# Seeding the reuse semaphores of the edge, max and node phases so that their waits start above zero

A Trainium2 kernel in raw Bass, reviewed for correctness before it was run.

## The reference

~~~python
import numpy as np
import jax
import jax.numpy as jnp
def _softmax(x, axis=-1):
    return jax.nn.softmax(x, axis=axis)
def _gelu(x):
    return jax.nn.gelu(x, approximate=True)
def _silu(x):
    return jax.nn.silu(x)
def _sigmoid(x):
    return jax.nn.sigmoid(x)
def _layernorm(x, axis=-1, eps=1e-05):
    m = jnp.mean(x, axis=axis, keepdims=True)
    v = jnp.var(x, axis=axis, keepdims=True)
    return (x - m) / jnp.sqrt(v + eps)
def _scatter_add(tgt, idx, src, axis=0):
    return tgt.at[idx].add(src)
def _segment_sum(src, seg, n):
    return jax.ops.segment_sum(src, seg, n)
kernel_name = 'mk_gnn_resnorm_d4_gnn_r32_164522'
def setup_inputs(seed: int=0):
    np.random.seed(seed)
    _w = jnp.asarray
    def _rec_inputs():
        import jax
        import jax.numpy as jnp
        _gk = jax.random.key(seed)
        x = -0.000125 + 0.9999 * jax.random.normal(jax.random.fold_in(_gk, 1), (4096, 256), jnp.float32)
        src = jax.random.randint(jax.random.fold_in(_gk, 2), (65536,), 0, 4096, jnp.int32)
        dst = jnp.minimum((4096 * jax.random.uniform(jax.random.fold_in(_gk, 3), (65536,)) ** 2.0).astype(jnp.int32), 131071)
        _o = jnp.argsort(dst, stable=True)
        src = src[_o]
        dst = dst[_o]
        edge_attr_16 = 0.000241658 + 0.999772 * jax.random.normal(jax.random.fold_in(_gk, 12), (65536, 16), jnp.float32)
        edge_weight = jax.random.uniform(jax.random.fold_in(_gk, 14), (65536,), jnp.float32, 0.0, 1)
        return (x, src, dst, edge_attr_16, edge_weight)
    x, src, dst, edge_attr_16, edge_weight = _rec_inputs()
    def _L0_gnn_setup():
        import jax, jax.numpy as jnp
        import numpy as np
        N = 4096
        E = 16384
        G = 128
        D = 256
        L = 5
        FE = 16
        EPS = 1e-05
        key = jax.random.key(seed)
        ks = jax.random.split(key, 24)
        s = 0.05
        x = jax.random.normal(ks[0], (N, D), jnp.float32)
        edge_index = jax.random.randint(ks[1], (2, E), 0, N, jnp.int32)
        edge_attr = jax.random.normal(ks[2], (E, FE), jnp.float32)
        batch = jnp.repeat(jnp.arange(G, dtype=jnp.int32), N // G)
        We = jax.random.normal(ks[3], (L, FE, D), jnp.float32) * s
        be = jnp.zeros((L, D), jnp.float32)
        W1 = jax.random.normal(ks[4], (L, D, 2 * D), jnp.float32) * s
        b1 = jnp.zeros((L, 2 * D), jnp.float32)
        W2 = jax.random.normal(ks[5], (L, 2 * D, D), jnp.float32) * s
        b2 = jnp.zeros((L, D), jnp.float32)
        bn_g = jnp.ones((L, D), jnp.float32)
        bn_b = jnp.zeros((L, D), jnp.float32)
        bn_m = jax.random.normal(ks[6], (L, D), jnp.float32) * 0.1
        bn_v = jax.random.uniform(ks[7], (L, D), jnp.float32, 0.5, 1.5)
        Wv1 = jax.random.normal(ks[8], (L - 1, D, D), jnp.float32) * s
        bv1 = jnp.zeros((L - 1, D), jnp.float32)
        vn_g = jnp.ones((L - 1, D), jnp.float32)
        vn_b = jnp.zeros((L - 1, D), jnp.float32)
        vn_m = jax.random.normal(ks[9], (L - 1, D), jnp.float32) * 0.1
        vn_v = jax.random.uniform(ks[10], (L - 1, D), jnp.float32, 0.5, 1.5)
        Wv2 = jax.random.normal(ks[11], (L - 1, D, D), jnp.float32) * s
        bv2 = jnp.zeros((L - 1, D), jnp.float32)
        vn_emb0 = jnp.zeros((D,), jnp.float32)
        return dict(x=x, edge_index=edge_index, edge_attr=edge_attr, batch=batch, vn_emb0=vn_emb0, We=We, be=be, W1=W1, b1=b1, W2=W2, b2=b2, bn_g=bn_g, bn_b=bn_b, bn_m=bn_m, bn_v=bn_v, Wv1=Wv1, bv1=bv1, vn_g=vn_g, vn_b=vn_b, vn_m=vn_m, vn_v=vn_v, Wv2=Wv2, bv2=bv2)
    _L0_gnn_all = _L0_gnn_setup()
    _L0_gnn_in = {k: v for k, v in _L0_gnn_all.items() if k in ('vn_emb0', 'We', 'be', 'W1', 'b1', 'W2', 'b2', 'bn_g', 'bn_b', 'bn_m', 'bn_v', 'Wv1', 'bv1', 'vn_g', 'vn_b', 'vn_m', 'vn_v', 'Wv2', 'bv2')}
    del _L0_gnn_all
    def _L1_gnn_setup():
        import jax, jax.numpy as jnp
        import numpy as np
        N, E, C = (50000, 25000, 256)
        EPS = 1e-05
        key = jax.random.key(seed)
        ks = jax.random.split(key, 6)
        s = 1.0 / np.sqrt(C)
        return {'x': jax.random.normal(ks[0], (N, C), jnp.float32), 'edge_weight': jax.random.uniform(ks[1], (E,), jnp.float32), 'W_rel': jax.random.normal(ks[2], (C, C), jnp.float32) * s, 'b_rel': jnp.zeros((C,), jnp.float32), 'W_root': jax.random.normal(ks[3], (C, C), jnp.float32) * s, 'gamma': jnp.ones((C,), jnp.float32), 'beta': jnp.zeros((C,), jnp.float32), 'edge_index': jax.random.randint(ks[4], (2, E), 0, N, jnp.int32), 'batch': jnp.zeros((N,), jnp.int32)}
    _L1_gnn_all = _L1_gnn_setup()
    _L1_gnn_in = {k: v for k, v in _L1_gnn_all.items() if k in ('W_rel', 'b_rel', 'W_root', 'gamma', 'beta')}
    del _L1_gnn_all
    def _L2_gnn_setup():
        import jax, jax.numpy as jnp
        import numpy as np
        N = 50000
        E = 25000
        IN = 256
        H = 8
        C = 32
        NEG_SLOPE = 0.2
        key = jax.random.key(seed)
        k0, k1, k2, k3, k4 = jax.random.split(key, 5)
        x = jax.random.normal(k0, (N, IN), jnp.float32)
        edge_index = jax.random.randint(k1, (2, E), 0, N, dtype=jnp.int64)
        W = jax.random.normal(k2, (IN, H * C), jnp.float32) / np.sqrt(IN).astype(np.float32)
        att_src = jax.random.normal(k3, (H, C), jnp.float32) * 0.1
        att_dst = jax.random.normal(k4, (H, C), jnp.float32) * 0.1
        bias = jnp.zeros((H * C,), jnp.float32)
        return {'x': x, 'edge_index': edge_index, 'W': W, 'att_src': att_src, 'att_dst': att_dst, 'bias': bias}
    _L2_gnn_all = _L2_gnn_setup()
    _L2_gnn_in = {k: v for k, v in _L2_gnn_all.items() if k in ('W', 'att_src', 'att_dst', 'bias')}
    del _L2_gnn_all
    def _L3_gnn_setup():
        import jax, jax.numpy as jnp
        import numpy as np
        N_NODES = 50000
        def _gcn_conv(h, src, dst, norm, W, b, n_nodes):
            h = h @ W
            msg = h[src] * norm[:, None]
            out = jax.ops.segment_sum(msg, dst, num_segments=n_nodes)
            return out + b
        key = jax.random.key(seed)
        ks = jax.random.split(key, 9)
        d = 256
        E = 25000
        inp = {'x': jax.random.normal(ks[0], (N_NODES, d), dtype=jnp.float32), 'edge_index': jax.random.randint(ks[1], (2, E), 0, N_NODES, dtype=jnp.int64)}
        scale = 1.0 / np.sqrt(d)
        for i in range(3):
            inp[f'W{i + 1}'] = jax.random.normal(ks[2 + 2 * i], (d, d), dtype=jnp.float32) * scale
            inp[f'b{i + 1}'] = jnp.zeros((d,), dtype=jnp.float32)
        return inp
    _L3_gnn_all = _L3_gnn_setup()
    _L3_gnn_in = {k: v for k, v in _L3_gnn_all.items() if k in ('W1', 'b1', 'W2', 'b2', 'W3', 'b3')}
    del _L3_gnn_all
    return {'x': x, 'src': src, 'dst': dst, 'edge_attr_16': edge_attr_16, 'edge_weight': edge_weight, 'L0_gnn_vn_emb0': _L0_gnn_in['vn_emb0'], 'L0_gnn_We': _L0_gnn_in['We'], 'L0_gnn_be': _L0_gnn_in['be'], 'L0_gnn_W1': _L0_gnn_in['W1'], 'L0_gnn_b1': _L0_gnn_in['b1'], 'L0_gnn_W2': _L0_gnn_in['W2'], 'L0_gnn_b2': _L0_gnn_in['b2'], 'L0_gnn_bn_g': _L0_gnn_in['bn_g'], 'L0_gnn_bn_b': _L0_gnn_in['bn_b'], 'L0_gnn_bn_m': _L0_gnn_in['bn_m'], 'L0_gnn_bn_v': _L0_gnn_in['bn_v'], 'L0_gnn_Wv1': _L0_gnn_in['Wv1'], 'L0_gnn_bv1': _L0_gnn_in['bv1'], 'L0_gnn_vn_g': _L0_gnn_in['vn_g'], 'L0_gnn_vn_b': _L0_gnn_in['vn_b'], 'L0_gnn_vn_m': _L0_gnn_in['vn_m'], 'L0_gnn_vn_v': _L0_gnn_in['vn_v'], 'L0_gnn_Wv2': _L0_gnn_in['Wv2'], 'L0_gnn_bv2': _L0_gnn_in['bv2'], 'L1_gnn_W_rel': _L1_gnn_in['W_rel'], 'L1_gnn_b_rel': _L1_gnn_in['b_rel'], 'L1_gnn_W_root': _L1_gnn_in['W_root'], 'L1_gnn_gamma': _L1_gnn_in['gamma'], 'L1_gnn_beta': _L1_gnn_in['beta'], 'L2_gnn_W': _L2_gnn_in['W'], 'L2_gnn_att_src': _L2_gnn_in['att_src'], 'L2_gnn_att_dst': _L2_gnn_in['att_dst'], 'L2_gnn_bias': _L2_gnn_in['bias'], 'L3_gnn_W1': _L3_gnn_in['W1'], 'L3_gnn_b1': _L3_gnn_in['b1'], 'L3_gnn_W2': _L3_gnn_in['W2'], 'L3_gnn_b2': _L3_gnn_in['b2'], 'L3_gnn_W3': _L3_gnn_in['W3'], 'L3_gnn_b3': _L3_gnn_in['b3']}
def reference(x, src, dst, edge_attr_16, edge_weight, L0_gnn_vn_emb0, L0_gnn_We, L0_gnn_be, L0_gnn_W1, L0_gnn_b1, L0_gnn_W2, L0_gnn_b2, L0_gnn_bn_g, L0_gnn_bn_b, L0_gnn_bn_m, L0_gnn_bn_v, L0_gnn_Wv1, L0_gnn_bv1, L0_gnn_vn_g, L0_gnn_vn_b, L0_gnn_vn_m, L0_gnn_vn_v, L0_gnn_Wv2, L0_gnn_bv2, L1_gnn_W_rel, L1_gnn_b_rel, L1_gnn_W_root, L1_gnn_gamma, L1_gnn_beta, L2_gnn_W, L2_gnn_att_src, L2_gnn_att_dst, L2_gnn_bias, L3_gnn_W1, L3_gnn_b1, L3_gnn_W2, L3_gnn_b2, L3_gnn_W3, L3_gnn_b3):
    import jax
    import jax.numpy as jnp
    def _L0_gnn_ref(x, edge_index, edge_attr, batch, vn_emb0, We, be, W1, b1, W2, b2, bn_g, bn_b, bn_m, bn_v, Wv1, bv1, vn_g, vn_b, vn_m, vn_v, Wv2, bv2):
        import jax, jax.numpy as jnp
        import numpy as np
        N = 4096
        E = 16384
        G = 128
        D = 256
        L = 5
        FE = 16
        EPS = 1e-05
        src, dst = (edge_index[0], edge_index[1])
        vn = jnp.tile(vn_emb0[None, :], (G, 1))
        h = x
        for l in range(L):
            h_in = h + vn[batch]
            emsg = jax.nn.relu(h_in[src] + edge_attr @ We[l] + be[l])
            agg = jax.ops.segment_sum(emsg, dst, num_segments=N)
            t = h_in + agg
            t = jax.nn.relu(t @ W1[l] + b1[l]) @ W2[l] + b2[l]
            t = (t - bn_m[l]) * (bn_g[l] * jax.lax.rsqrt(bn_v[l] + EPS)) + bn_b[l]
            if l < L - 1:
                t = jax.nn.relu(t)
            h = t + h_in
            if l < L - 1:
                vt = jax.ops.segment_sum(h_in, batch, num_segments=G) + vn
                z = vt @ Wv1[l] + bv1[l]
                z = (z - vn_m[l]) * (vn_g[l] * jax.lax.rsqrt(vn_v[l] + EPS)) + vn_b[l]
                z = jax.nn.relu(z) @ Wv2[l] + bv2[l]
                vn = vn + z
        return h
    def _L1_gnn_ref(x, edge_weight, W_rel, b_rel, W_root, gamma, beta, edge_index, batch):
        import jax, jax.numpy as jnp
        import numpy as np
        N, E, C = (50000, 25000, 256)
        EPS = 1e-05
        src, dst = (edge_index[0], edge_index[1])
        msg = x[src] * edge_weight[:, None]
        agg = jax.ops.segment_sum(msg, dst, num_segments=x.shape[0])
        out = agg @ W_rel.T + b_rel + x @ W_root.T
        mean = out.mean(axis=0)
        var = out.var(axis=0)
        out = (out - mean) * jax.lax.rsqrt(var + EPS) * gamma + beta
        out = jax.nn.relu(out)
        out = jax.nn.relu(out + x)
        return out
    def _L2_gnn_ref(x, edge_index, W, att_src, att_dst, bias):
        import jax, jax.numpy as jnp
        import numpy as np
        N = 50000
        E = 25000
        IN = 256
        H = 8
        C = 32
        NEG_SLOPE = 0.2
        n = x.shape[0]
        loops = jnp.arange(n, dtype=edge_index.dtype)
        ei = jnp.concatenate([edge_index, jnp.stack([loops, loops], axis=0)], axis=1)
        src, dst = (ei[0], ei[1])
        h = (x @ W).reshape(n, H, C)
        a_src = jnp.sum(h * att_src, axis=-1)
        a_dst = jnp.sum(h * att_dst, axis=-1)
        alpha = jax.nn.leaky_relu(a_src[src] + a_dst[dst], NEG_SLOPE)
        amax = jax.ops.segment_max(alpha, dst, num_segments=n)
        amax = jnp.where(jnp.isfinite(amax), amax, 0.0)
        ex = jnp.exp(alpha - amax[dst])
        denom = jax.ops.segment_sum(ex, dst, num_segments=n)
        coef = ex / (denom[dst] + 1e-16)
        msg = h[src] * coef[:, :, None]
        out = jax.ops.segment_sum(msg, dst, num_segments=n)
        return out.reshape(n, H * C) + bias
    def _L3_gnn_ref(x, edge_index, W1, b1, W2, b2, W3, b3):
        import jax, jax.numpy as jnp
        import numpy as np
        N_NODES = 50000
        def _gcn_conv(h, src, dst, norm, W, b, n_nodes):
            h = h @ W
            msg = h[src] * norm[:, None]
            out = jax.ops.segment_sum(msg, dst, num_segments=n_nodes)
            return out + b
        n = x.shape[0]
        loop = jnp.arange(n, dtype=edge_index.dtype)
        src = jnp.concatenate([edge_index[0], loop])
        dst = jnp.concatenate([edge_index[1], loop])
        deg = jax.ops.segment_sum(jnp.ones_like(dst, dtype=x.dtype), dst, num_segments=n)
        dinv = jnp.where(deg > 0, jax.lax.rsqrt(deg), 0.0)
        norm = dinv[src] * dinv[dst]
        h = _gcn_conv(x, src, dst, norm, W1, b1, n)
        h = jax.nn.relu(h)
        h = _gcn_conv(h, src, dst, norm, W2, b2, n)
        h = jax.nn.relu(h)
        h = _gcn_conv(h, src, dst, norm, W3, b3, n)
        return h
    edge_index = jnp.stack([src, dst])
    batch0 = jnp.zeros((4096,), jnp.int32)
    x = _layernorm(x + _L0_gnn_ref(x, edge_index, edge_attr_16, batch0, L0_gnn_vn_emb0, L0_gnn_We, L0_gnn_be, L0_gnn_W1, L0_gnn_b1, L0_gnn_W2, L0_gnn_b2, L0_gnn_bn_g, L0_gnn_bn_b, L0_gnn_bn_m, L0_gnn_bn_v, L0_gnn_Wv1, L0_gnn_bv1, L0_gnn_vn_g, L0_gnn_vn_b, L0_gnn_vn_m, L0_gnn_vn_v, L0_gnn_Wv2, L0_gnn_bv2), axis=-1)
    x = _layernorm(x + _L1_gnn_ref(x, edge_weight, L1_gnn_W_rel, L1_gnn_b_rel, L1_gnn_W_root, L1_gnn_gamma, L1_gnn_beta, edge_index, batch0), axis=-1)
    x = _layernorm(x + _L2_gnn_ref(x, edge_index, L2_gnn_W, L2_gnn_att_src, L2_gnn_att_dst, L2_gnn_bias), axis=-1)
    x = _layernorm(x + _L3_gnn_ref(x, edge_index, L3_gnn_W1, L3_gnn_b1, L3_gnn_W2, L3_gnn_b2, L3_gnn_W3, L3_gnn_b3), axis=-1)
    return x
_drawn_inputs = setup_inputs
def setup_inputs(seed=0):
    import zlib
    import numpy as np
    out = dict(_drawn_inputs(seed))
    spreads = {'L0_gnn_vn_emb0': (0.0, 0.1),
     'L0_gnn_be': (0.0, 0.8),
     'L0_gnn_b1': (0.0, 0.8),
     'L0_gnn_b2': (0.0, 0.8),
     'L0_gnn_bn_g': (1.0, 0.2),
     'L0_gnn_bn_b': (0.0, 0.8),
     'L0_gnn_bv1': (0.0, 0.8),
     'L0_gnn_vn_g': (1.0, 0.2),
     'L0_gnn_vn_b': (0.0, 0.8),
     'L0_gnn_bv2': (0.0, 0.8),
     'L1_gnn_b_rel': (0.0, 0.8),
     'L1_gnn_gamma': (1.0, 0.566),
     'L1_gnn_beta': (0.0, 0.1),
     'L2_gnn_bias': (0.0, 0.1),
     'L3_gnn_b1': (0.0, 0.1),
     'L3_gnn_b2': (0.0, 0.1),
     'L3_gnn_b3': (0.0, 0.1)}
    factors = {'edge_attr_16': 8.0,
     'edge_weight': 2.668,
     'L0_gnn_We': 8.0,
     'L0_gnn_bn_m': 8.0,
     'L0_gnn_vn_m': 8.0,
     'L1_gnn_W_root': 5.554,
     'L2_gnn_att_src': 4.32,
     'L2_gnn_att_dst': 8.0}
    for name, (base, spread) in spreads.items():
        noise = np.random.default_rng([zlib.crc32(name.encode()), seed]).standard_normal(out[name].shape)
        drawn = base * np.exp(spread * noise) if base else spread * noise
        out[name] = jnp.asarray(drawn.astype(out[name].dtype))
    for name, factor in factors.items():
        out[name] = (out[name] * factor).astype(out[name].dtype)
    return out
~~~

## The kernel before

This version passed the check below.

Parts that the change does not touch are left out, as marked.

~~~python
import numpy as np
import concourse.bass as bass
from concourse import mybir
from contextlib import ExitStack
F32 = mybir.dt.float32
I32 = mybir.dt.int32
ALU = mybir.AluOpType
ACT = mybir.ActivationFunctionType
AX = mybir.AxisListType
P = 128
N = 4096
D = 256
E = 65536
FE = 16
L = 5
DH = 2 * D
HEADS = 8
C = D // HEADS
NB = N // P
NT = E // P
U = 8
NO = NT // U
NG = NO // 2
RING = 2 * U
GW = D + HEADS
AW = D + HEADS + 1
RW = AW + 3
EPS = 1e-5
BIG = 1e38
PLAIN, MESSAGE, WEIGHTED, ATTEND = range(4)
DVE, PE = mybir.EngineType.DVE, mybir.EngineType.PE
def build(nc, x, src, dst, edge_attr, edge_weight, vn_emb0, We, be, W1, b1, W2, b2, bn_g, bn_b, bn_m, bn_v,
# ... lines 33 to 35 left out
    with ctx:
        def sb(name, shape, dt=F32):
            return ctx.enter_context(nc.sbuf_tensor(name, shape, dt))
        def pb(name, shape):
            return ctx.enter_context(nc.psum_tensor(name, shape, F32))
        def sem(name):
            return ctx.enter_context(nc.semaphore(name))
        node_table = nc.dram_tensor("node_table", [N, D], F32, kind="Internal").ap()
        att_table = nc.dram_tensor("att_table", [N, GW], F32, kind="Internal").ap()
        score_table = nc.dram_tensor("score_table", [N, HEADS], F32, kind="Internal").ap()
        target_table = nc.dram_tensor("target_table", [N, 2 * HEADS], F32, kind="Internal").ap()
        range_scratch = nc.dram_tensor("range_scratch", [NO, 2], I32, kind="Internal").ap()
        H = sb("H", [P, NB * D])
        AGG = sb("AGG", [P, NB * AW])
        EAT = sb("EAT", [P, NO * P])
        Y = EAT
# ... lines 52 to 54 left out
        S = sb("S", [P, U, P])
# ... lines 56 to 102 left out
        al = sb("al", [P, U, HEADS])
        cand = sb("cand", [P, U, HEADS])
        cmax = sb("cmax", [P, HEADS])
        psE = pb("psE", [P, 4 * 512])
        psA = pb("psA", [P, 512])
        psT = pb("psT", [P, 512])
        psO = pb("psO", [P, 512])
        psV = pb("psV", [P, 512])
        gathered = [sem(f"gathered{q}") for q in range(RING)]
        gathered_d = [sem(f"gathered_d{q}") for q in range(RING)]
        octet_free = sem("octet_free")
        onehot_ready = sem("onehot_ready")
        onehot_used = sem("onehot_used")
        unit_added = sem("unit_added")
        enc_staged = sem("enc_staged")
        encoded = sem("encoded")
        pre_added = sem("pre_added")
        message = sem("message")
        logits = sem("logits")
        exps = sem("exps")
        weighed = sem("weighed")
        d16_ready = sem("d16_ready")
        scoresT = sem("scoresT")
        runs_ready = sem("runs_ready")
        runsT = sem("runsT")
        picks_ready = sem("picks_ready")
        t_in = sem("t_in")
        t_done = sem("t_done")
        t_copied = sem("t_copied")
        hid_done = sem("hid_done")
        hid_relu = sem("hid_relu")
        o_done = sem("o_done")
        o_used = sem("o_used")
        tab_ready = sem("tab_ready")
        stored = [sem("stored0"), sem("stored1")]
        stored_s = [sem("stored_s0"), sem("stored_s1")]
        par = sem("par")
        sq = sem("sq")
        sqp = sem("sqp")
        loads_seen = sem("loads_seen")
        nd = nc.vector.alloc_register("units_dve")
        npe = nc.tensor.alloc_register("units_pe")
        def flat(ap):
            return ap.rearrange("p a b -> p (a b)")
        def copied(o, i):
            return nc.vector.tensor_scalar(o, i, 1.0, None, ALU.mult)
        def row_bcast(ap):
            return ap.partition_broadcast(P)
        def span_of(eng, h):
            lo = eng.value_load(span_row[0:1, bass.ds(2 * h, 1)], min_val=0, max_val=NB - 1)
            cnt = eng.value_load(span_row[0:1, bass.ds(2 * h + 1, 1)], min_val=1, max_val=NB)
            return lo, cnt
        def edge_pass(kind, k, l=0, loads=None):
            width = AW if kind == ATTEND else D
            gw = GW if kind == ATTEND else D
            table = att_table if kind == ATTEND else node_table
            with nc.Block() as block:
                @block.sync
                def _(sp):
                    if loads:
                        loads(sp)
                @block.gpsimd
                def _(pool):
                    with pool.Fori(0, NG) as i:
                        for half in range(2):
                            r = slice(U * half, U * half + U)
                            cols = bass.ds(RING * i + U * half, U)
                            pool.wait_ge(octet_free, NO * k + 2 * i + 1 + half)
                            nc.gpsimd.tensor_copy(idx[:, r], src_i[:, cols])
                            if kind == ATTEND:
                                nc.gpsimd.tensor_copy(idx_d[:, r], dst_i[:, cols])
                            pool.drain()
                            for q in range(U * half, U * half + U):
                                nc.gpsimd.indirect_dma_start(
                                    ring[:, q, 0:gw], None, table,
                                    bass.IndirectOffsetOnAxis(ap=idx[:, q:q + 1], axis=0)).then_inc(gathered[q], 16)
                                if kind == ATTEND:
                                    nc.gpsimd.indirect_dma_start(
                                        gt[:, q, :], None, target_table,
                                        bass.IndirectOffsetOnAxis(ap=idx_d[:, q:q + 1], axis=0)
                                    ).then_inc(gathered_d[q], 16)
                @block.tensor
                def _(pe):
                    with pe.Fori(0, NG) as i:
                        for half in range(2):
                            o = NO * l + 2 * i + half
                            if kind == MESSAGE:
                                pe.wait_ge(enc_staged, o + 1)
                                pe.wait_ge(pre_added, U * o)
                                for g in range(U // 2):
                                    nc.tensor.matmul(psE[:, 512 * g:512 * g + 512], el[:, half, :],
                                                     WeBig[:, 512 * g:512 * g + 512],
                                                     start=True, stop=True).then_inc(encoded, 1)
                            _, cnt = span_of(pe, 2 * i + half)
                            with pe.Fori(0, cnt) as _j:
                                c = pe.snap(npe)
                                pe.wait_ge(unit_added, c)
                                for u in range(U):
                                    q = U * half + u
                                    if kind == MESSAGE:
                                        pe.wait_ge(message, U * o + u + 1)
                                    elif kind == ATTEND:
                                        pe.wait_ge(weighed, U * (2 * i + half) + u + 1)
                                    else:
                                        pe.wait_ge(gathered[q], 16 * (NG * k + i + 1))
                                    pe.wait_ge(onehot_ready, c + u + 1)
                                    mm = nc.tensor.matmul(psA[:, 0:width], S[:, u, :], ring[:, q, 0:width],
                                                          start=(u == 0), stop=(u == U - 1))
                                    mm.then_inc(onehot_used, 1)
                                pe.reg_add(npe, npe, U)
                            pe.drain().then_inc(octet_free, 1)
                @block.scalar
                def _(act):
                    if kind == MESSAGE:
                        with act.Fori(0, NG) as i:
                            for half in range(2):
                                o = NO * l + 2 * i + half
                                act.wait_ge(encoded, U + 4 * (o - 1))
                                nc.scalar.copy(el[:, half, :], EAT[:, bass.ds((2 * i + half) * P, P)]
                                               ).then_inc(enc_staged, 1)
                                for u in range(U):
                                    q = U * half + u
                                    act.wait_ge(pre_added, U * o + u + 1)
                                    nc.scalar.activation(ring[:, q, 0:D], ring[:, q, 0:D], ACT.Relu
                                                         ).then_inc(message, 1)
                    if kind == ATTEND:
                        with act.Fori(0, NG) as i:
                            for half in range(2):
                                act.wait_ge(logits, 2 * i + half + 1)
                                nc.scalar.activation(ring[:, U * half:U * half + U, D:GW], al[:, :, :], ACT.Exp
                                                     ).then_inc(exps, 1)
                @block.vector
                def _(dve):
                    nc.vector.memset(AGG[:, :], 0.0)
                    dve.drain()
                    with dve.Fori(0, NG) as i:
                        for half in range(2):
                            h = 2 * i + half
                            o = NO * l + h
                            if kind == MESSAGE:
                                for u in range(U):
                                    q = U * half + u
                                    dve.wait_ge(gathered[q], 16 * (NG * k + i + 1))
                                    dve.wait_ge(encoded, 4 * o + u // 2 + 1 + U)
                                    nc.vector.tensor_tensor(ring[:, q, 0:D], ring[:, q, 0:D],
                                                            psE[:, D * u:D * u + D], ALU.add).then_inc(pre_added, 1)
                            if kind == ATTEND:
                                for u in range(U):
                                    q = U * half + u
                                    dve.wait_ge(gathered[q], 16 * (NG * k + i + 1))
                                    dve.wait_ge(gathered_d[q], 16 * (i + 1))
                                r = slice(U * half, U * half + U)
                                nc.vector.tensor_tensor(al[:, :, :], ring[:, r, D:GW], gt[:, r, 0:HEADS], ALU.add)
                                dve.drain()
                                nc.vector.scalar_tensor_tensor(al[:, :, :], al[:, :, :], 0.2, al[:, :, :],
                                                               ALU.mult, ALU.max)
                                dve.drain()
                                nc.vector.tensor_tensor(al[:, :, :], al[:, :, :], gt[:, r, HEADS:2 * HEADS],
                                                        ALU.subtract).then_inc(logits, 1)
                                dve.wait_ge(exps, h + 1)
                                for u in range(U):
                                    q = U * half + u
                                    hv = ring[:, q, 0:D].rearrange("p (h c) -> p h c", h=HEADS)
                                    nc.vector.tensor_tensor(
                                        hv, hv, ring[:, q, D:GW].unsqueeze(2).to_broadcast([P, HEADS, C]),
                                        ALU.mult).then_inc(weighed, 1)
                            lo, cnt = span_of(dve, h)
                            with dve.Fori(0, cnt) as j:
                                c = dve.snap(nd)
                                blk = nc.s_assert_within(lo + j, 0, NB - 1,
                                                         skip_runtime_bounds_check_because="lo + cnt <= NB")
                                for u in range(U):
                                    dve.wait_ge(onehot_used, c + u + 1)
                                    t = U * h + u
                                    nc.vector.tensor_scalar(
                                        S[:, u, :], iota[:, bass.ds(blk * P, P)], dst_f[:, bass.ds(t, 1)],
                                        weight[:, bass.ds(t, 1)] if kind == WEIGHTED else None,
                                        ALU.is_equal, ALU.mult if kind == WEIGHTED else ALU.bypass
                                    ).then_inc(onehot_ready, 1)
                                dve.wait_ge(onehot_used, c + 2 * U)
                                dve.wait_ge(unit_added, c)
                                a = AGG[:, bass.ds(blk * AW, width)]
                                nc.vector.tensor_tensor(a, a, psA[:, 0:width], ALU.add).then_inc(unit_added, U)
                                dve.reg_add(nd, nd, U)
        def max_pass(k):
            with nc.Block() as block:
                @block.gpsimd
                def _(pool):
                    with pool.Fori(0, NG) as i:
                        pool.wait_ge(scoresT, i)
                        nc.gpsimd.tensor_copy(idx[:, :], src_i[:, bass.ds(RING * i, RING)])
                        pool.drain()
                        for q in range(RING):
                            nc.gpsimd.indirect_dma_start(
                                gs[:, HEADS * q:HEADS * q + HEADS], None, score_table,
                                bass.IndirectOffsetOnAxis(ap=idx[:, q:q + 1], axis=0)).then_inc(gathered[q], 16)
                @block.tensor
                def _(pe):
                    with pe.Fori(0, NG) as i:
                        for q in range(RING):
                            pe.wait_ge(gathered[q], 16 * (NG * k + i + 1))
                        pe.wait_ge(d16_ready, i + 1)
                        nc.tensor.transpose(psE[:, 0:P], gs[:, :], ident[:, :])
                        nc.tensor.transpose(psE[:, 512:512 + P], d16[:, :], ident[:, :]).then_inc(scoresT, 1)
                        pe.wait_ge(runs_ready, i + 1)
                        nc.tensor.transpose(psE[:, 1024:1024 + P], run[:, :], ident[:, :])
                        nc.tensor.transpose(psE[:, 1536:1536 + P], last[:, :], ident[:, :]).then_inc(runsT, 1)
                        pe.wait_ge(picks_ready, i + 1)
                        for half in range(2):
                            _, cnt = span_of(pe, 2 * i + half)
                            with pe.Fori(0, cnt) as _j:
                                c = pe.snap(npe)
                                pe.wait_ge(unit_added, c)
                                for u in range(U):
                                    pe.wait_ge(onehot_ready, c + u + 1)
                                    nc.tensor.matmul(psA[:, (HEADS + 1) * u:(HEADS + 1) * (u + 1)], S[:, u, :],
                                                     picks[:, U * half + u, :], start=True, stop=True
                                                     ).then_inc(onehot_used, 1)
                                pe.reg_add(npe, npe, U)
                            pe.drain().then_inc(octet_free, 1)
                @block.vector
                def _(dve):
                    nc.vector.memset(DTp[:, 0:P], -1.0)
                    nc.vector.memset(DTp[:, 2 * P:3 * P], -2.0)
                    nc.vector.memset(GTp[:, 0:P], 0.0)
                    nc.vector.tensor_copy(a_max[:, :, :], a_src[:, :, :])
                    dve.drain()
                    uns = dve.value_load(unsorted_i[0:1, 0:1], min_val=0, max_val=1)
                    am = flat(a_max[:, :, :])
                    GT, DT = GTp[:, P:2 * P], DTp[:, P:2 * P]
                    with dve.Fori(0, NG) as i:
                        dve.wait_ge(scoresT, i)
                        copied(d16[:, :].rearrange("p (q h) -> p q h", h=HEADS),
                               dst_f[:, bass.ds(RING * i, RING)].unsqueeze(2).to_broadcast([P, RING, HEADS])
                               ).then_inc(d16_ready, 1)
                        dve.wait_ge(scoresT, i + 1)
                        nc.vector.tensor_copy(GT, psE[:, 0:P])
                        nc.vector.tensor_copy(DT, psE[:, 512:512 + P])
                        dve.drain()
                        with dve.If(uns > 0):
                            nc.vector.tensor_copy(run[:, :], GT)
                            nc.vector.memset(last[:, :], 1.0)
                            dve.drain()
                            with dve.Fori(1, P) as s:
                                nc.vector.tensor_tensor(pen[:, :], DT, DTp[:, bass.ds(P - s, P)], ALU.is_equal)
                                dve.drain()
                                nc.vector.tensor_scalar(pen[:, :], pen[:, :], 1.0, BIG, ALU.subtract, ALU.mult)
                                dve.drain()
                                nc.vector.tensor_tensor(pen[:, :], pen[:, :], GTp[:, bass.ds(P - s, P)], ALU.add)
                                dve.drain()
                                nc.vector.tensor_tensor(run[:, :], run[:, :], pen[:, :], ALU.max)
                                dve.drain()
                                nc.vector.tensor_tensor(pen[:, :], DT, DTp[:, bass.ds(s + P, P)], ALU.not_equal)
                                dve.drain()
                                nc.vector.tensor_tensor(last[:, :], last[:, :], pen[:, :], ALU.mult)
                                dve.drain()
                        with dve.Else():
                            nc.vector.tensor_tensor(pen[:, :], DT, DTp[:, P - 1:2 * P - 1], ALU.not_equal)
                            nc.vector.tensor_tensor(last[:, :], DT, DTp[:, P + 1:2 * P + 1], ALU.not_equal)
                            dve.drain()
                            nc.vector.tensor_scalar(pen[:, :], pen[:, :], -BIG, None, ALU.mult)
                            dve.drain()
                            nc.vector.tensor_tensor_scan(run[:, :], pen[:, :], GT, -BIG, ALU.add, ALU.max)
                            dve.drain()
                        nc.vector.tensor_tensor(run[:, :], run[:, :], last[:, :], ALU.mult).then_inc(runs_ready, 1)
                        dve.wait_ge(runsT, i + 1)
                        nc.vector.tensor_copy(picks[:, :, 0:HEADS],
                                              psE[:, 1024:1024 + P].rearrange("p (q h) -> p q h", h=HEADS))
                        nc.vector.tensor_copy(picks[:, :, HEADS:HEADS + 1],
                                              psE[:, 1536:1536 + P].rearrange("p (q h) -> p q h", h=HEADS)[:, :, 0:1]
                                              ).then_inc(picks_ready, 1)
                        for half in range(2):
                            h = 2 * i + half
                            lo, cnt = span_of(dve, h)
                            with dve.Fori(0, cnt) as j:
# ... lines 378 to 396 left out
                                nc.vector.tensor_tensor(a, a, cmax[:, :], ALU.max)
                                dve.drain().then_inc(unit_added, U)
                                dve.reg_add(nd, nd, U)
        def staged(eng, *stages):
            for b in range(2):
                for s, stage in enumerate(stages):
                    if b >= s:
                        stage(b - s, (b - s) % 2, (b - s) // 2)
            with eng.Fori(1, NB // 2) as j:
                for q in range(2):
                    for s, stage in enumerate(stages):
                        stage(2 * j + (q - s), (q - s) % 2, j + (q - s) // 2)
            for b in range(NB, NB + 2):
                for s, stage in enumerate(stages):
                    if b - s < NB:
                        stage(b - s, (b - s) % 2, (b - s) // 2)
        turned = (psT, psV)
        def result_of(q):
            return psE[:, 512 * (2 + q):512 * (2 + q) + D]
        def node_phase(m, pre, post, hidden=False, second=False, bias=False, store=None, st=0, pool_post=None,
                       loads=None):
            def ready(b):
                return NB * m + b + 3
            def free(b):
                return NB * m + b + 1
            def rest(b, q, hb):
                pass
            with nc.Block() as block:
                @block.sync
                def _(sp):
                    if loads:
                        loads(sp)
                    def put(b, q, hb):
                        sp.wait_ge(tab_ready, NB * st + b + 1)
                        store(sp, b, q).then_inc(stored[q], 16)
                    if store:
                        staged(sp, put)
                        for q in range(2):
                            sp.wait_ge(stored[q], 16 * (NB // 2) * (st + 1))
                        sp.sem_inc(loads_seen, 1)
                @block.gpsimd
                def _(pool):
                    def add(b, q, hb):
                        pool.wait_ge(o_used, ready(b))
                        pool.wait_ge(stored[q], 16 * ((NB // 2) * st + hb))
                        pool_post(pool, b, q).then_inc(tab_ready, 1)
                    if pool_post:
                        staged(pool, add)
                @block.vector
                def _(dve):
                    def before(b, q, hb):
                        dve.wait_ge(t_done, free(b))
                        pre(dve, b, q).then_inc(t_in, 1)
                    def after(b, q, hb):
                        dve.wait_ge(o_done, ready(b))
                        if store and not pool_post:
                            dve.wait_ge(stored[q], 16 * ((NB // 2) * st + hb))
                        post(dve, b, q).then_inc(o_used, 1)
                        if store and not pool_post:
                            dve.drain().then_inc(tab_ready, 1)
                    if hidden:
                        staged(dve, before, rest, after)
                    else:
                        staged(dve, before, after)
                @block.tensor
                def _(pe):
                    def turn(b, q, hb):
                        pe.wait_ge(t_in, ready(b))
                        pe.wait_ge(t_copied, free(b))
                        for f in range(2):
                            ins = nc.tensor.transpose(turned[q][:, P * f:P * f + P],
                                                      tin[:, q, P * f:P * f + P], ident[:, :])
                        if second:
                            for f in range(2):
                                ins = nc.tensor.transpose(turned[q][:, D + P * f:D + P * f + P],
                                                          tin2[:, q, P * f:P * f + P], ident[:, :])
                        ins.then_inc(t_done, 1)
                    def hid(b, q, hb):
                        pe.wait_ge(t_copied, ready(b))
                        pe.wait_ge(hid_relu, free(b))
                        for j in range(4):
                            for f in range(2):
                                ins = nc.tensor.matmul(psE[:, 512 * q + P * j:512 * q + P * j + P],
                                                       w1_sb[:, f, P * j:P * j + P], tT[:, q, P * f:P * f + P],
                                                       start=(f == 0), stop=(f == 1))
                        ins.then_inc(hid_done, 1)
                    def result(b, q, hb):
                        pe.wait_ge(hid_relu if hidden else t_copied, ready(b))
                        pe.wait_ge(o_used, free(b))
                        terms = ([(hT[:, q, P * j:P * j + P], w2_sb[:, j, :]) for j in range(4)] if hidden else
                                 [(tT[:, q, P * f:P * f + P], wa_sb[:, f, :]) for f in range(2)])
                        if second:
# ... lines 489 to 497 left out
                    else:
                        staged(pe, turn, result)
                        pe.sem_inc(hid_done, NB)
                @block.scalar
                def _(act):
                    def copy(b, q, hb):
                        act.wait_ge(t_done, ready(b))
                        act.wait_ge(hid_done if hidden else o_done, free(b))
                        ins = nc.scalar.copy(tT[:, q, :], turned[q][:, 0:D])
                        if second:
                            ins = nc.scalar.copy(tT2[:, q, :], turned[q][:, D:2 * D])
                        ins.then_inc(t_copied, 1)
                    def relu(b, q, hb):
                        act.wait_ge(hid_done, ready(b))
                        act.wait_ge(o_done, free(b))
                        for j in range(4):
                            ins = nc.scalar.activation(hT[:, q, P * j:P * j + P],
# ... lines 515 to 517 left out
                    if hidden:
                        staged(act, copy, relu)
                    else:
                        staged(act, copy)
        def on_vector(steps):
            with nc.Block() as block:
# ... lines 524 to 528 left out
        def on_scalar(steps):
            with nc.Block() as block:
                @block.scalar
                def _(act):
                    for step in steps:
                        step()
                        act.drain()
        def on_tensor(steps):
            with nc.Block() as block:
# ... lines 538 to 542 left out
            return t[:, bass.ds(b * pitch, w)] if not isinstance(b, int) else t[:, b * pitch:b * pitch + w]
        def whole(t, w=D, pitch=D):
            return t[:, 0:NB * pitch].rearrange("p (b f) -> p b f", f=pitch)[:, :, 0:w]
        def over(row, nb=NB):
            return row.unsqueeze(1).to_broadcast([P, nb, D])
        def dma_block(*copies):
            with nc.Block() as block:
                @block.sync
                def _(sp):
                    copy_in(sp, block_copied, block_count, *copies)
        block_copied = sem("block_copied")
        block_count = [0]
        def copy_in(sp, s, count, *copies):
            for o, i in copies:
                sp.dma_start(o, i).then_inc(s, 16)
            count[0] += 16 * len(copies)
            sp.wait_ge(s, count[0])
        node_view = node_table.rearrange("(b p) f -> p b f", p=P)
        dma_block((src_i[:, :].rearrange("p (h u) -> p h u", u=U), src.rearrange("(h p u) -> p h u", p=P, u=U)),
                  (dst_i[:, :].rearrange("p (h u) -> p h u", u=U), dst.rearrange("(h p u) -> p h u", p=P, u=U)),
                  (weight[:, :].rearrange("p (h u) -> p h u", u=U),
                   edge_weight.rearrange("(h p u) -> p h u", p=P, u=U)),
                  (whole(H), x.rearrange("(b p) f -> p b f", p=P)),
                  (vn[:, :], row_bcast(vn_emb0)))
        iota_t = AGG[:, 0:N].bitcast(I32)
        with nc.Block() as block:
            @block.gpsimd
            def _(pool):
                nc.gpsimd.iota(iota_t, pattern=[[1, N]], base=0, channel_multiplier=0)
                nc.gpsimd.iota(iota_i[:, :], pattern=[[1, P]], base=0, channel_multiplier=-1)
            @block.tensor
            def _(pe):
                pe.reg_mov(npe, 0)
                pe.sem_inc(octet_free, 2)
                pe.sem_inc(onehot_used, U)
                pe.sem_inc(encoded, 8)
                for s in (t_in, t_done, t_copied, hid_done, hid_relu, o_done, o_used):
                    pe.sem_inc(s, 2)
            @block.vector
            def _(dve):
                dve.reg_mov(nd, 0)
                nc.vector.memset(ones[:, :], 1.0)
                nc.vector.memset(eps[:, :], EPS)
                nc.vector.memset(WeBig[:, :], 0.0)
                nc.vector.memset(ring[:, :, AW - 1:AW], 1.0)
                nc.vector.tensor_copy(dst_f[:, :], dst_i[:, :])
        blk_t = AGG[:, N:N + NT].bitcast(I32)
        on_vector([
            lambda: nc.vector.tensor_copy(iota[:, :], iota_t),
            lambda: nc.vector.tensor_scalar(ident[:, :], iota_i[:, :], 0.0, None, ALU.is_equal),
            lambda: nc.vector.tensor_scalar(blk_t, dst_i[:, :], P.bit_length() - 1, None, ALU.arith_shift_right),
            lambda: nc.vector.tensor_reduce(small[:, 0:NO], blk_t.rearrange("p (h u) -> p h u", u=U), AX.X, ALU.min),
            lambda: nc.vector.tensor_reduce(small[:, NO:2 * NO], blk_t.rearrange("p (h u) -> p h u", u=U),
                                            AX.X, ALU.max),
        ])
        on_tensor([lambda: nc.tensor.transpose(psT[0:NO, 0:P], small[:, 0:NO], ident[:, :]),
                   lambda: nc.tensor.transpose(psT[0:NO, P:2 * P], small[:, NO:2 * NO], ident[:, :])] +
                  [(lambda c=c: nc.tensor.transpose(psE[:, P * c:P * c + P], dst_f[:, P * c:P * c + P], ident[:, :]))
                   for c in range(NT // P)])
        on_vector([
            lambda: nc.vector.tensor_reduce(spans[:, 0:1], psT[0:NO, 0:P], AX.X, ALU.min),
            lambda: nc.vector.tensor_reduce(spans[:, 1:2], psT[0:NO, P:2 * P], AX.X, ALU.max),
            lambda: nc.vector.tensor_tensor(spans[:, 1:2], spans[:, 1:2], spans[:, 0:1], ALU.subtract),
            lambda: nc.vector.tensor_scalar_add(spans[:, 1:2], spans[:, 1:2], 1.0),
            lambda: nc.vector.tensor_copy(spans_i[:, :], spans[:, :]),
            lambda: nc.vector.tensor_copy(AGG[:, 0:NT], psE[:, 0:NT]),
            lambda: nc.vector.tensor_tensor(
                AGG[:, NT:2 * NT].rearrange("p (c e) -> p c e", e=P)[:, :, 0:P - 1],
                AGG[:, 0:NT].rearrange("p (c e) -> p c e", e=P)[:, :, 0:P - 1],
                AGG[:, 0:NT].rearrange("p (c e) -> p c e", e=P)[:, :, 1:P], ALU.is_gt),
            lambda: nc.vector.tensor_reduce(
# ... lines 614 to 643 left out
        def load_we(sp, s, value, l):
# ... lines 645 to 647 left out
            sp.wait_ge(s, value)
            sp.sem_inc(loads_seen, 1)
        def at(t, l):
            return t[bass.ds(l, 1)].squeeze(0) if not isinstance(l, int) else t[l]
# ... lines 652 to 663 left out
        ROWS = 8
        def layer(l, last_layer):
            def loads(sp):
# ... lines 667 to 675 left out
                sp.wait_ge(layer_loaded, 16 * n * (l + 1))
                sp.sem_inc(loads_seen, 1)
            edge_pass(MESSAGE, l, l, loads)
            if not last_layer:
# ... lines 680 to 729 left out
            def post(dve, b, q):
# ... lines 731 to 735 left out
                return nc.vector.tensor_tensor(h, h, vn[:, :], ALU.add)
            def table_rows(pool, b, q):
                return nc.gpsimd.tensor_tensor(tab[:, q, 0:D], blk(H, b), be_row[:, :], ALU.add)
            def store(sp, b, q):
# ... lines 740 to 742 left out
            else:
                with nc.Block() as block:
                    @block.sync
                    def _(sp):
                        load_we(sp, we_loaded, 16 * (U + 1) * (l + 2), l + 1)
                node_phase(l, pre, post, hidden=True, bias=True, store=store, st=l, pool_post=table_rows)
        agg_pitch = AW
        def node_rows(b):
# ... lines 751 to 754 left out
        def virtual_loads(sp, l):
# ... lines 756 to 763 left out
            sp.wait_ge(virtual_loaded, 16 * n * (l + 1))
            sp.sem_inc(loads_seen, 1)
        with nc.Fori(0, L - 1) as l:
            layer(l, False)
# ... lines 768 to 858 left out
        def store_att(sp, b, q):
            t = att_table[bass.ds(b * P, P), :] if not isinstance(b, int) else att_table[b * P:b * P + P, :]
            return sp.dma_start(t, tab[:, q, :])
        node_phase(L + 1, pre_h, post_att, store=store_att, st=L - 1)
        dma_block((score_table.rearrange("(b p) h -> p b h", p=P), a_src[:, :, :]))
        max_pass(L + 1)
# ... lines 865 to 910 left out
        for n, (w, bb) in enumerate(((gW1, gb1), (gW2, gb2), (gW3, gb3))):
            dma_block((wa_sb[:, :, :], col_w(w)))
            node_phase(L + 2 + n, pre_conv if n else pre_h, post_conv, store=store_conv, st=L + n)
            dma_block((rows[:, 0, :], row_bcast(bb)))
            edge_pass(PLAIN, L + 3 + n)
# ... lines 916 to 923 left out
_INS = ["x", "src", "dst", "edge_attr_16", "edge_weight", "L0_gnn_vn_emb0", "L0_gnn_We", "L0_gnn_be", "L0_gnn_W1",
# ... lines 925 to 929 left out
def kernel(**inputs):
# ... lines 931 to 934 left out
    for name in _INS:
        a = np.ascontiguousarray(inputs[name])
        arrays[f"in_{name}"] = a
        args.append(nc.dram_tensor(f"in_{name}", a.shape, mybir.dt.from_np(a.dtype), kind="ExternalInput").ap())
    args.append(nc.dram_tensor("out_dram", [N, D], F32, kind="ExternalOutput").ap())
# ... lines 940 to 943 left out
~~~

## The change

Several buffer-reuse waits began at the value zero and relied on an untouched semaphore to let the first trip through. The change gives `unit_added`, `pre_added`, `scoresT` and the two `stored` semaphores an opening credit in the initial tensor block, as `octet_free`, `onehot_used`, `encoded` and the node-phase semaphores already have. Every wait on them is raised by the same credit, so each still names the same producing event. The unused pair `stored_s` is dropped.

~~~diff
--- before.py
+++ after.py
@@ -134,9 +134,8 @@
         o_done = sem("o_done")
         o_used = sem("o_used")
         tab_ready = sem("tab_ready")
         stored = [sem("stored0"), sem("stored1")]
-        stored_s = [sem("stored_s0"), sem("stored_s1")]
         par = sem("par")
         sq = sem("sq")
         sqp = sem("sqp")
         loads_seen = sem("loads_seen")
@@ -187,17 +186,17 @@
                         for half in range(2):
                             o = NO * l + 2 * i + half
                             if kind == MESSAGE:
                                 pe.wait_ge(enc_staged, o + 1)
-                                pe.wait_ge(pre_added, U * o)
+                                pe.wait_ge(pre_added, U * o + U)
                                 for g in range(U // 2):
                                     nc.tensor.matmul(psE[:, 512 * g:512 * g + 512], el[:, half, :],
                                                      WeBig[:, 512 * g:512 * g + 512],
                                                      start=True, stop=True).then_inc(encoded, 1)
                             _, cnt = span_of(pe, 2 * i + half)
                             with pe.Fori(0, cnt) as _j:
                                 c = pe.snap(npe)
-                                pe.wait_ge(unit_added, c)
+                                pe.wait_ge(unit_added, c + U)
                                 for u in range(U):
                                     q = U * half + u
                                     if kind == MESSAGE:
                                         pe.wait_ge(message, U * o + u + 1)
@@ -221,9 +220,9 @@
                                 nc.scalar.copy(el[:, half, :], EAT[:, bass.ds((2 * i + half) * P, P)]
                                                ).then_inc(enc_staged, 1)
                                 for u in range(U):
                                     q = U * half + u
-                                    act.wait_ge(pre_added, U * o + u + 1)
+                                    act.wait_ge(pre_added, U * o + U + u + 1)
                                     nc.scalar.activation(ring[:, q, 0:D], ring[:, q, 0:D], ACT.Relu
                                                          ).then_inc(message, 1)
                     if kind == ATTEND:
                         with act.Fori(0, NG) as i:
@@ -279,18 +278,18 @@
                                         weight[:, bass.ds(t, 1)] if kind == WEIGHTED else None,
                                         ALU.is_equal, ALU.mult if kind == WEIGHTED else ALU.bypass
                                     ).then_inc(onehot_ready, 1)
                                 dve.wait_ge(onehot_used, c + 2 * U)
-                                dve.wait_ge(unit_added, c)
+                                dve.wait_ge(unit_added, c + U)
                                 a = AGG[:, bass.ds(blk * AW, width)]
                                 nc.vector.tensor_tensor(a, a, psA[:, 0:width], ALU.add).then_inc(unit_added, U)
                                 dve.reg_add(nd, nd, U)
         def max_pass(k):
             with nc.Block() as block:
                 @block.gpsimd
                 def _(pool):
                     with pool.Fori(0, NG) as i:
-                        pool.wait_ge(scoresT, i)
+                        pool.wait_ge(scoresT, i + 1)
                         nc.gpsimd.tensor_copy(idx[:, :], src_i[:, bass.ds(RING * i, RING)])
                         pool.drain()
                         for q in range(RING):
                             nc.gpsimd.indirect_dma_start(
@@ -311,9 +310,9 @@
                         for half in range(2):
                             _, cnt = span_of(pe, 2 * i + half)
                             with pe.Fori(0, cnt) as _j:
                                 c = pe.snap(npe)
-                                pe.wait_ge(unit_added, c)
+                                pe.wait_ge(unit_added, c + U)
                                 for u in range(U):
                                     pe.wait_ge(onehot_ready, c + u + 1)
                                     nc.tensor.matmul(psA[:, (HEADS + 1) * u:(HEADS + 1) * (u + 1)], S[:, u, :],
                                                      picks[:, U * half + u, :], start=True, stop=True
@@ -330,13 +329,13 @@
                     uns = dve.value_load(unsorted_i[0:1, 0:1], min_val=0, max_val=1)
                     am = flat(a_max[:, :, :])
                     GT, DT = GTp[:, P:2 * P], DTp[:, P:2 * P]
                     with dve.Fori(0, NG) as i:
-                        dve.wait_ge(scoresT, i)
+                        dve.wait_ge(scoresT, i + 1)
                         copied(d16[:, :].rearrange("p (q h) -> p q h", h=HEADS),
                                dst_f[:, bass.ds(RING * i, RING)].unsqueeze(2).to_broadcast([P, RING, HEADS])
                                ).then_inc(d16_ready, 1)
-                        dve.wait_ge(scoresT, i + 1)
+                        dve.wait_ge(scoresT, i + 2)
                         nc.vector.tensor_copy(GT, psE[:, 0:P])
                         nc.vector.tensor_copy(DT, psE[:, 512:512 + P])
                         dve.drain()
                         with dve.If(uns > 0):
@@ -431,15 +430,15 @@
                         store(sp, b, q).then_inc(stored[q], 16)
                     if store:
                         staged(sp, put)
                         for q in range(2):
-                            sp.wait_ge(stored[q], 16 * (NB // 2) * (st + 1))
+                            sp.wait_ge(stored[q], 16 * ((NB // 2) * (st + 1) + 1))
                         sp.sem_inc(loads_seen, 1)
                 @block.gpsimd
                 def _(pool):
                     def add(b, q, hb):
                         pool.wait_ge(o_used, ready(b))
-                        pool.wait_ge(stored[q], 16 * ((NB // 2) * st + hb))
+                        pool.wait_ge(stored[q], 16 * ((NB // 2) * st + hb + 1))
                         pool_post(pool, b, q).then_inc(tab_ready, 1)
                     if pool_post:
                         staged(pool, add)
                 @block.vector
@@ -449,9 +448,9 @@
                         pre(dve, b, q).then_inc(t_in, 1)
                     def after(b, q, hb):
                         dve.wait_ge(o_done, ready(b))
                         if store and not pool_post:
-                            dve.wait_ge(stored[q], 16 * ((NB // 2) * st + hb))
+                            dve.wait_ge(stored[q], 16 * ((NB // 2) * st + hb + 1))
                         post(dve, b, q).then_inc(o_used, 1)
                         if store and not pool_post:
                             dve.drain().then_inc(tab_ready, 1)
                     if hidden:
@@ -574,9 +573,14 @@
             def _(pe):
                 pe.reg_mov(npe, 0)
                 pe.sem_inc(octet_free, 2)
                 pe.sem_inc(onehot_used, U)
-                pe.sem_inc(encoded, 8)
+                pe.sem_inc(encoded, U)
+                pe.sem_inc(unit_added, U)
+                pe.sem_inc(pre_added, U)
+                pe.sem_inc(scoresT, 1)
+                pe.sem_inc(stored[0], 16)
+                pe.sem_inc(stored[1], 16)
                 for s in (t_in, t_done, t_copied, hid_done, hid_relu, o_done, o_used):
                     pe.sem_inc(s, 2)
             @block.vector
             def _(dve):
~~~

## The check

The check is the build for the chip, then a run in the instruction-level simulator with its race detector on. The run must end, and the outputs must be finite and agree with the reference within bounds. The ways it can end:

A. it passes
B. a data race: two accesses to the same memory (SBUF, PSUM or DRAM) that nothing orders, a PSUM bank conflict among them
C. a semaphore race: a wait that different increments can meet, or an increment or clear that is not ordered with a wait and can change what the wait sees
D. deadlock or hang: instructions wait on each other for ever, whether the build finds the cycle, the simulator stops, or the run times out
E. NaN or inf turns up in an output or on the way
F. wrong values: finite, but they differ from the reference by more than the check allows
G. a read of memory that was never written or still holds another tile's data, or an access out of bounds
H. the build refuses the kernel: no space, an operand or instruction that the hardware rules do not allow, or a check of the builder such as low-precision accumulation
I. the chip stops the program with an error

## The review, before the run

The change moves semaphore origins and nothing else. No operand, address or instruction order changes. The risk is a wait shifted by the wrong amount, a wait left behind, or a seed that is not ordered before its users.

**Seeds.** All come from the tensor queue in the block holding `pe.reg_mov(npe, 0)`. Nothing in that block waits on them, and every later use is in another `nc.Block()`. The passing version already seeds `t_in` and `o_used` (raised by Vector) and `t_copied` (raised by Scalar) from this place. Cross-engine seeding therefore has a precedent. `encoded` goes from 8 to `U`, which is 8.

**`pre_added`, seed 8.**
- Vector adds one per tile, 8 per octet.
- Tensor overwrites `psE` for octet o after `U * o + U`, which is the seed plus all earlier octets.
- Octet 0 needs 8 and has 8. Octet 1 needs 16, met by the eighth add of octet 0.
- Scalar's Relu waits for `U * o + U + u + 1`, so for o=0, u=0 it needs 9, the first real add. A missed shift here would have let Relu run early, but it is shifted.
- `o` contains `NO * l`, so the count continues over layers.

**`unit_added`, seed 8.**
- `npe` and `nd` start at 0 and grow by 8 per unit.
- Tensor may reuse `psA` at `c + U`. Unit 0 needs 8, the seed; unit 1 needs 16, raised by Vector's add out of `psA`.
- Vector's own wait before the AGG update has the same shift.
- `max_pass` Tensor is shifted too, and its Vector side still raises by `U` on a drain after the last max.
- Part of that Vector loop is not shown. An unshifted own-queue wait there would be weaker, but the drain at the end of each unit already orders the work.

**`scoresT`, seed 1.**
- `max_pass` is called once.
- Pool's refill of `idx` and `gs` waits for `i + 1`, which is i finished transposes.
- Vector's rewrite of `d16` waits for the same value.
- Its read of `psE` waits for `i + 2`, this trip's transpose. At i=0 that is 2, which the seed alone cannot meet. All three shown waits moved.

**`stored[q]`, seed 16.**
- Each parity makes 16 stores per phase, 256 counts.
- Reuse of `tab[:, q]` waits for `16 * ((NB // 2) * st + hb + 1)`. With st=0, hb=0 that is 16, the seed; with hb=1 it is 32, the first store landed.
- The closing wait for st=0 is 16·17=272, exactly seed plus 256. The last phase, st=7, ends at 2064.
- The st sequence is 0–3 in layers, 4 for attention, 5–7 for convolutions, with no gap.
- Only one store per parity is in flight, because `tab_ready` follows the reuse wait. Partial counts from two DMAs cannot mix.

**Least trusted place.** `pe.sem_inc(stored[0], 16)` puts an engine increment on a DMA semaphore. The Trainium skill's "DMA: Bandwidth & Descriptors" advises a dedicated semaphore that is zero at the first DMA use. Here the seed is a whole 16, lands blocks earlier, and every wait remains a multiple of 16. Wait arithmetic and ordering therefore stay sound; only an explicit builder or detector rule against mixing would object.

**`stored_s`.** No shown line uses it. Every store helper shown returns one DMA counted on `stored[q]`, and the score table goes through `dma_block`. A hidden use would be a name error at build, which looks unlikely.

**Other checks.**
- Semaphore range: `gathered` already exceeds 5000, so 2064 is not a new extreme.
- Registers: `c + U` equals the existing `c + u + 1` at u=7.
- Cycles: among the reuse waits every first-trip wait is met by its seed, and the data waits still name the same producing events, so no new circular wait appears.
- Numerics, layouts, PSUM banks and initialisation are untouched.

Chances: A 0.87, B 0.02, C 0.04, D 0.03, E 0.00, F 0.01, G 0.00, H 0.03, I 0.00.

Forecast: A

## The result

The version passed the check.

## Which parts matter

Each of these was run through the same check:

- the change without its part at lines 138 to 191 (from `stored_s = [sem("stored_s0"), sem("stored_s1")]`) of the kernel before: passed the check
- the change without its part at lines 199 to 225 (from `pe.wait_ge(unit_added, c)`) of the kernel before: read memory that it had not written, or went out of bounds ("RuntimeError: Attempt to read data for sbuf tensor ring (id: 11) accessed memory that's uninitialized")
- the change without its part at lines 441 to 578 (from `pool.wait_ge(stored[q], 16 * ((NB // 2) * st + hb))`) of the kernel before: deadlocked ("DeadlockException: Deadlock detected! / simulate(): machine quiescent with 23 timeline(s) still parked — deadlock: /   core 0 I-1326: parked on SemWait { wait: SyncWait { sync_type: semaphore, id: 97, ant_name: Some("barrier_Pool_Activation_PE_DVE_SP_release"), wait_mode: sem_ge_imm, wait_value: Some(1), wait_reg: None }, receive_overhead_ns: 0 }")

## Why

The change gives five reuse semaphores a non-zero origin and raises their waits by the same amount. It holds because each shown wait still names the same producing event as before.

**Relu and `pre_added`.** The seed is 8. At `act.wait_ge(pre_added, U * o + U + u + 1)` with o=0 and u=0, Scalar needs 9, so the first Vector add must have happened. One left-out run decides this place. With the parts at lines 199 to 225 back in their old form and the seed kept, that wait asks for 1 and the seed meets it. Scalar then reads `ring` before any gather or add. The tool reported "Attempt to read data for sbuf tensor ring (id: 11) accessed memory that's uninitialized". That part also reverts `pe.wait_ge(unit_added, c)`, but the message concerns `ring`, which fits the Relu.

**Tensor's `pre_added` wait.** The new line is `pe.wait_ge(pre_added, U * o + U)`. Without this part the wait asks for one octet less than it should, and the check still passed. The code explains it. Scalar issues the copy that raises `enc_staged` for octet o after its eight Relus of octet o-1. The last of those waited for `U * (o - 1) + U + 8`, which is `U * o + U`. Tensor's `pe.wait_ge(enc_staged, o + 1)` therefore already implies that `psE` has been read within a pass. The same run restores the `stored_s` line, so dropping that line is not needed for correctness either.

**The seeds.** Without the part at lines 441 to 578 the new increments are missing and the run deadlocked. In code order, Tensor's wait on `pre_added` stands before its `psE` matmuls, and Vector's wait on `encoded` stands before its adds. At octet 0 Tensor waits for 8 on `pre_added` with 0 there, and only Vector's adds raise it. Vector waits for 9 on `encoded`, which holds 8 from its older seed, and only Tensor's matmuls raise it further. Each waits for the other. The tool names only a parked barrier, so this place comes from reading the code. The part also reverts two `stored` waits, but a wait lowered to its old value cannot be what blocks.

**`psA` and `unit_added`.** Unit 0 needs `c + U` = 8, the seed. Unit 1 needs 16, which Vector's add out of `psA` supplies. An unshifted Tensor wait would open one unit early. Whether that alone fails was not run; the `onehot_ready` waits may cover part of it.

**`scoresT`.** The seed is 1. Vector reads `psE` after `i + 2`, so trip 0 needs a real transpose. Left at `i + 1`, the seed would let that read go before the transpose. Not run.

**`stored[q]`.** The seed is 16. Each phase makes 16 stores per parity, so the first closing wait is 16·17 = 272, the seed plus 256. An unshifted closing wait would be met after 15 stores and could leave the last one in flight. Not run.

The evidence does not settle whether each shifted wait is needed by itself. Three runs cover groups of lines, and the shifts between lines 225 and 441 were not left out in any of them.

## On a chip

The pass does not show how a chip treats `pe.sem_inc(stored[0], 16)` on a semaphore that DMAs also raise. The Trainium skill's "DMA: Bandwidth & Descriptors" says that a DMA semaphore should be dedicated and must be 0 at its first DMA use, and this code gives it 16 beforehand. The waits remain whole multiples of 16, so the arithmetic is sound, but nothing shown tests that use on hardware.

## The review in hindsight

The forecast was right, and the deciding step was to set each wait against seed plus producers with numbers. The line "for o=0, u=0 it needs 9, the first real add. A missed shift here would have let Relu run early, but it is shifted" was borne out by the run that read uninitialised `ring`. The claim that "every first-trip wait is met by its seed" has its counterpart in the deadlock when the seeds are absent.

It was also right to single out the engine increment on a DMA semaphore as the least trusted place. It closed that doubt for the check, though not for a chip, by the whole multiple of 16 and the block order, and the pass agrees that no builder or detector rule objected.

One small gap is real. The review treats `U * o + U` as the guard on `psE` and does not trace `enc_staged` back through Scalar's queue. The run without that shift passed, because Scalar's copy for octet o follows eight Relus that already waited for the same count. Following that chain would have shown that this shift is backed by another wait.

## What to carry to other kernels

When a semaphore gets an opening credit, list every wait on it and raise each by that credit, including waits for data as well as waits for reuse. A data wait left behind can be met by the seed and read too early, as `ring` showed; raised waits without the seed can deadlock on the first trip. Before giving a credit to a semaphore that DMAs raise, check the rule named under On a chip. A missed shift can also stay hidden where another semaphore already implies the same order, so a pass does not prove that every wait is right.
